# A change to a kernel

A Trainium2 kernel in Tile for eight cores. Each change is traced through the code before it is run; then its result is given, and at the end why.

## The inputs

From the reference program:

~~~python
kernel_name = 'mk_flamingo_gated_d2_seqx_r8_63ba83'
~~~

The reference program's inputs, by name, type and shape, before any split over the cores:

~~~text
x: bfloat16 [64, 64, 128]
ctx_1024: bfloat16 [64, 64, 128]
g_xattn: bfloat16 [2]
g_ffn: bfloat16 [2]
L0_xattn_Wq: bfloat16 [128, 128]
L0_xattn_bq: bfloat16 [128]
L0_xattn_Wk: bfloat16 [128, 128]
L0_xattn_bk: bfloat16 [128]
L0_xattn_Wv: bfloat16 [128, 128]
L0_xattn_bv: bfloat16 [128]
L0_ffn_centroids: bfloat16 [8, 128]
L0_ffn_ln_g: bfloat16 [8, 128]
L0_ffn_ln_b: bfloat16 [8, 128]
L0_ffn_w1: bfloat16 [8, 512, 128]
L0_ffn_b1: bfloat16 [8, 512]
L0_ffn_w2: bfloat16 [8, 128, 512]
L0_ffn_b2: bfloat16 [8, 128]
L1_xattn_Wq: bfloat16 [128, 128]
L1_xattn_bq: bfloat16 [128]
L1_xattn_Wk: bfloat16 [128, 128]
L1_xattn_bk: bfloat16 [128]
L1_xattn_Wv: bfloat16 [128, 128]
L1_xattn_bv: bfloat16 [128]
L1_ffn_wg_red: bfloat16 [16, 128]
L1_ffn_wg: bfloat16 [8, 16]
L1_ffn_w1: bfloat16 [8, 128, 512]
L1_ffn_b1: bfloat16 [8, 512]
L1_ffn_w2: bfloat16 [8, 512, 128]
L1_ffn_b2: bfloat16 [8, 128]
~~~

## The kernel

This version passes the check below.

~~~python
import math
import concourse.bass as bass
from concourse import mybir
ALL = ("core_a", "core_b", "hbm")
F32 = mybir.dt.float32
F16 = mybir.dt.float16
BF = mybir.dt.bfloat16
I32 = mybir.dt.int32
A = mybir.ActivationFunctionType
OP = mybir.AluOpType
AX = mybir.AxisListType
ET = mybir.EngineType
NT, E, C = 4, 8, 128
NS = E * C
EPS = 1e-5
def input_shard_spec():
    return {
        "x": (ALL, None, None),
        "ctx_1024": (ALL, None, None),
        "L0_ffn_w1": (ALL, None, None),
        "L0_ffn_w2": (ALL, None, None),
        "L0_ffn_ln_g": (ALL, None),
        "L0_ffn_ln_b": (ALL, None),
        "L0_ffn_b1": (ALL, None),
        "L1_ffn_w1": (ALL, None, None),
        "L1_ffn_w2": (ALL, None, None),
        "L1_ffn_b1": (ALL, None),
    }
def kernel(tc, ins, outs):
    nc = tc.nc
    v, s, g, pe = nc.vector, nc.scalar, nc.gpsimd, nc.tensor
    out = outs[0]
    with (
        tc.sbuf_pool(name="c", bufs=1) as cp,
        tc.sbuf_pool(name="w", bufs=3) as wp,
        tc.psum_pool(name="pm", bufs=2) as pm,
        tc.psum_pool(name="ph", bufs=3) as ph,
        tc.psum_pool(name="py", bufs=2) as py,
        tc.psum_pool(name="pacc", bufs=1) as pacc,
    ):
        def ct(shape, dt, name):
            return cp.tile(shape, dt, name=name)
        def bank(name):
            return pm.tile([128, 512], F32, name=name, tag="pm")
        def bank2(name):
            return ph.tile([128, 512], F32, name=name, tag="pp")
        tok = lambda ap: ap.rearrange("b s d -> (b s) d").rearrange("(T p j) d -> p T j d", p=128, j=2)
        xb = ct([128, NT, 128], BF, "xb")
        cb = ct([128, NT, 128], BF, "cb")
        w1n = ct([128, 4, 128], BF, "w1n")
        w2n = ct([128, 512], BF, "w2n")
        wqkv = ct([128, 6, 128], BF, "wqkv")
        cols = ct([128, 8], BF, "cols")
        gt = ct([128, 4], BF, "gt")
        bvb = ct([128, 2, 128], BF, "bvb")
        b1r = ct([1, 2, 512], BF, "b1r")
        cen = ct([8, 128], BF, "cen")
        wgr = ct([16, 128], BF, "wgr")
        wg = ct([8, 16], BF, "wg")
        b2b = ct([128, 2, E, 128], BF, "b2b")
        w1o = ct([128, 512], BF, "w1o")
        mine = ct([128, 2, 1024], BF, "mine")
        ident = ct([128, 128], BF, "ident")
        ones = ct([128, 128], BF, "ones")
        U = ct([128, 128], BF, "U")
        Cm = ct([128, 128], BF, "Cm")
        identh = ct([128, 128], F16, "identh")
        iotah = ct([128, NS], F16, "iotah")
        sli = ct([128, E], I32, "sli")
        slot = ct([128, E], F32, "slot")
        fi = ct([128, E], F32, "fi")
        rev = ct([128, NT, E], F32, "rev")
        ec = ct([128, NT, E], BF, "ec")
        eps1 = ct([128, 1], F32, "eps1")
        eps2 = ct([128, 1], F32, "eps2")
        one = ct([128, 1], F32, "one")
        negm = ct([128, 128], BF, "negm")
        posm = ct([128, 128], BF, "posm")
        lnsc = ct([128, 1], F32, "lnsc")
        glb = ct([128, 2], BF, "glb")
        gcol = ct([128, 1], F32, "gcol")
        b1h = ct([1, 2, 512], BF, "b1h")
        tg = ct([128, 4], F32, "tg")
        every = ct([128, 2, E, 1024], BF, "every")
        GT = ct([128, 2, 128], BF, "GT")
        u = ct([128, 2], BF, "u")
        wvT = ct([128, 2, 128], BF, "wvT")
        V = ct([128, 2, 4, 128], BF, "V")
        cT = ct([128, 2, 4, 64], BF, "cT")
        Kt = ct([128, 2, 2, 4, 64], BF, "Kt")
        UC = ct([128, 2, 2, 64], F32, "UC")
        gw = ct([128, 2, 2, E], BF, "gw")
        order = tc.manual_schedule(engines={ET.PE, ET.DVE, ET.Activation, ET.Pool, ET.SP})
        order.__enter__()
        nc.sync.dma_start(out=xb[:].rearrange("p (T j) d -> p T j d", j=2), in_=tok(ins["x"][:, :, :]))
        nc.scalar.dma_start(out=wqkv[:, 0, :], in_=ins["L0_xattn_Wq"][:, :])
        nc.sync.dma_start(out=wqkv[:, 1, :], in_=ins["L0_xattn_Wk"][:, :])
        nc.scalar.dma_start(out=cb[:].rearrange("p (T j) d -> p T j d", j=2), in_=tok(ins["ctx_1024"][:, :, :]))
        s.preload_act_table_set("natural_log_exp_and_others")
        nc.sync.dma_start(out=w1n[:], in_=ins["L0_ffn_w1"][0, :, :].rearrange("(p c) d -> p c d", c=4))
        nc.sync.dma_start(out=w2n[:], in_=ins["L0_ffn_w2"][0, :, :])
        nc.sync.dma_start(out=cols[:, 2:3], in_=ins["L0_ffn_ln_g"][:, :].rearrange("o d -> d o"))
        nc.sync.dma_start(out=wqkv[:, 2, :], in_=ins["L0_xattn_Wv"][:, :])
        nc.sync.dma_start(out=bvb[:, 0, :], in_=ins["L0_xattn_bv"][:].partition_broadcast(128))
        nc.sync.dma_start(out=cen[:], in_=ins["L0_ffn_centroids"][:, :])
        nc.sync.dma_start(out=wg[:], in_=ins["L1_ffn_wg"][:, :])
        nc.sync.dma_start(out=wgr[:], in_=ins["L1_ffn_wg_red"][:, :])
        nc.sync.dma_start(out=b2b[:, 0, :, :], in_=ins["L0_ffn_b2"][:, :].partition_broadcast(128))
        nc.sync.dma_start(out=wqkv[:, 3, :], in_=ins["L1_xattn_Wq"][:, :])
        nc.sync.dma_start(out=wqkv[:, 4, :], in_=ins["L1_xattn_Wk"][:, :])
        nc.sync.dma_start(out=wqkv[:, 5, :], in_=ins["L1_xattn_Wv"][:, :])
        nc.sync.dma_start(out=cols[:, 1:2], in_=ins["L1_xattn_bq"][:].unsqueeze(1))
        nc.sync.dma_start(out=bvb[:, 1, :], in_=ins["L1_xattn_bv"][:].partition_broadcast(128))
        nc.sync.dma_start(out=w1o[:], in_=ins["L1_ffn_w1"][0, :, :])
        nc.sync.dma_start(out=mine[:, 1, 512:1024], in_=ins["L1_ffn_w2"][0, :, :].rearrange("(p c) d -> p (c d)", c=4))
        nc.sync.dma_start(out=b1r[:, 1, :], in_=ins["L1_ffn_b1"][:, :])
        nc.sync.dma_start(out=b2b[:, 1, :, :], in_=ins["L1_ffn_b2"][:, :].partition_broadcast(128))
        v.memset(ones[:], 1.0)
        v.memset(eps1[:], EPS)
        v.memset(eps2[:], EPS * EPS)
        v.memset(one[:], 1.0)
        v.memset(lnsc[:], -0.5 * math.log(128.0))
        v.memset(negm[:], -1.0 / 128)
        v.memset(posm[:], 1.0 / 128)
        g.affine_select(out=ident[:], in_=ones[:], compare_op=OP.is_equal, fill=0.0, base=0, pattern=[[-1, 128]], channel_multiplier=1)
        g.dma_start(out=cols[:, 0:1], in_=ins["L0_xattn_bq"][:].unsqueeze(1))
        g.dma_start(out=cols[:, 3:4], in_=ins["L0_ffn_ln_b"][:, :].rearrange("o d -> d o"))
        g.dma_start(out=b1r[:, 0, :], in_=ins["L0_ffn_b1"][:, :])
        g.dma_start(out=gt[:, 0:2], in_=ins["g_xattn"][:].partition_broadcast(128))
        g.dma_start(out=gt[:, 2:4], in_=ins["g_ffn"][:].partition_broadcast(128))
        g.tensor_scalar(Cm[:], ident[:], -1.0 / 128, None, OP.add)
        g.tensor_tensor(glb[:, 0:1], cols[:, 3:4], cols[:, 2:3], OP.subtract)
        g.tensor_scalar(glb[:, 0:1], glb[:, 0:1], 1.0 / 128, None, OP.mult)
        g.tensor_copy(gcol[:], cols[:, 2:3])
        g.tensor_scalar(b1h[:, 0, :], b1r[:, 0, :], 1.0 / 128, None, OP.mult)
        g.affine_select(out=U[:], in_=ones[:], compare_op=OP.is_gt, fill=0.0, base=0, pattern=[[1, 128]], channel_multiplier=-1)
        g.iota(iotah[:], pattern=[[1, NS]], base=0, channel_multiplier=0, allow_small_or_imprecise_dtypes=True)
        def bank3(name):
            return py.tile([128, 512], F32, name=name, tag="py")
        def transposes(src, mk=None):
            pb = (mk or bank)("pm_t")[:].bitcast(BF)[:, 0:len(src) * 128].rearrange("p (a b) -> p a b", b=128)
            for i, a in enumerate(src):
                pe.transpose(pb[:, i, :], a, ident[:])
            return pb
        def halves(ap):
            return ap.rearrange("p (T j) d -> p j T d", j=2)
        def stats(st, mv, x, ts):
            for t in ts:
                v.bn_stats(st[:, t, :], x[:, t, :])
            for t in ts:
                v.bn_aggr(mv[:, t, :], st[:, t, :])
        def rsq(dst, src, mul, eps, bias=0.0):
            s.activation(dst, src, A.Ln, scale=mul, bias=eps)
            s.activation(dst, dst, A.Exp, scale=-0.5, bias=bias)
        def attn_weights_pe(l, mk):
            pg = mk("pm_g")
            pe.matmul(pg[:, 0:128], lhsT=wqkv[:, 3 * l + 1, :], rhs=wqkv[:, 3 * l, :], start=True, stop=True)
            pe.matmul(pg[:, 128:129], lhsT=wqkv[:, 3 * l + 1, :], rhs=cols[:, l:l + 1], start=True, stop=True)
            return pg
        def attn_weights(l, pg):
            gm = ct([128, 1], F32, f"gm{l}")
            v.reduce_sum(gm[:], pg[:, 0:128], axis=AX.X)
            v.tensor_scalar(gm[:], gm[:], -1.0 / 128, None, OP.mult)
            v.tensor_scalar(GT[:, l, :], pg[:, 0:128], gm[:], None, OP.add)
            v.tensor_copy(u[:, l:l + 1], pg[:, 128:129])
        def key_bias(l, mk, scale):
            pu = mk("pm_u")
            for T in range(2):
                for w in range(4):
                    pe.matmul(pu[32 * w:32 * w + 32, T * 64:T * 64 + 64], lhsT=u[:, l:l + 1].to_broadcast([128, 32]), rhs=cT[:, T, w, :], start=True, stop=True)
            s.activation(UC[:, l, :, :].rearrange("p T k -> p (T k)"), pu[:, 0:128], A.Identity, scale=scale)
        def values_t(l, mk):
            pt = transposes([wqkv[:, 3 * l + 2, :]], mk)
            s.copy(wvT[:, l, :], pt[:, 0, :])
        def values(l, mk):
            pv = mk("pm_v")
            pe.matmul(pv[:].rearrange("p (w d) -> p w d", w=4), lhsT=posm[:], rhs=bvb[:, l, :].unsqueeze(1).to_broadcast([128, 4, 128]), start=True, stop=False, skip_group_check=True)
            for T in range(2):
                for w in range(4):
                    pe.matmul(pv[64 * T:64 * T + 64, w * 128:(w + 1) * 128], lhsT=cT[:, T, w, :], rhs=wvT[:, l, :], start=False, stop=True, skip_group_check=True)
            s.copy(V[:, l, :, :].rearrange("p q d -> p (q d)"), pv[:])
        def scores(l, xT, j, mk):
            S = mk("pm_S")[:, 0:128].rearrange("p (T k) -> p T k", T=2)
            for T in range(2):
                for w in range(4):
                    pe.matmul(S[32 * w:32 * w + 32, T, :], lhsT=xT[:, j, T, 32 * w:32 * w + 32], rhs=Kt[:, l, T, w, :], start=True, stop=True)
            return S
        def nothing():
            pass
        def attend(l, x, S, r, name, fills):
            nm = ct([128, 2, 2], F32, name + "nm")
            Sd = ct([128, 2, 2, 64], F32, name + "Sd")
            Ex = ct([128, 2, 2, 64], BF, name + "E")
            sm = ct([128, 2, 2], F32, name + "sm")
            ETr = ct([128, 2, 128], BF, name + "ET")
            for j in range(2):
                for T in range(2):
                    t = 2 * T + j
                    v.scalar_tensor_tensor(Sd[:, j, T, :], S[j][:, T, :], r[:, t:t + 1], UC[:, l, T, :], OP.mult, OP.add)
                v.reduce_max(nm[:, j, :], Sd[:, j, :, :], axis=AX.X, negate=True)
            fills[0]()
            x2 = ct([128, NT, 128], BF, name + "x")
            x2b = x2
            for j in range(2):
                for T in range(2):
                    s.activation(Ex[:, j, T, :], Sd[:, j, T, :], A.Exp, bias=nm[:, j, T:T + 1], accum_out=sm[:, j, T:T + 1])
                pt = transposes([Ex[:, j, :, :].rearrange("p a b -> p (a b)")])
                s.copy(ETr[:, j, :], pt[:, 0, :])
                fills[1 + j]()
            for j in range(2):
                v.reciprocal(sm[:, j, :], sm[:, j, :])
                v.tensor_scalar(sm[:, j, :], sm[:, j, :], tg[:, l:l + 1], None, OP.mult)
                for T in range(2):
                    t = 2 * T + j
                    pO = (bank3 if j == 0 else bank2)("pO")
                    for w in range(4):
                        pe.matmul(pO[32 * w:32 * w + 32, 0:128],
                                  lhsT=ETr[64 * T:64 * T + 64, j, 32 * w:32 * w + 32],
                                  rhs=V[64 * T:64 * T + 64, l, w, :], start=True, stop=True,
                                  tile_position=(64 * T, 32 * w))
                    v.scalar_tensor_tensor(x2[:, t, :], pO[:, 0:128], sm[:, j, T:T + 1], x[:, t, :], OP.mult, OP.add)
            return x2, x2b
        def turn_half(xT, x_, j, mk):
            pt = transposes([x_[:, 2 * T + j, :] for T in range(2)], mk)
            s.copy(xT[:, j, :, :], pt)
        def share(l):
            with tc.collective(replica_groups=[list(range(8))], shared_outs=[every[:, l, :, :]], sems=1) as cc:
                (recv,) = cc.sems
                cc.remote_dma_broadcast_einops(every[:, l, :, :], mine[:, l, :], remote_sem=recv, repeat="R p f -> S p R f")
                cc.wait_inc(recv, 16, acquire=[every[:, l, :, :]])
        def split_gate(l, pu):
            v.tensor_copy(gw[:, l, 0, :], pu)
            v.tensor_tensor(gw[:, l, 1, :], pu, gw[:, l, 0, :], OP.subtract)
        def logits(l, xT):
            plg = bank("pm_lg")
            for j in range(2):
                for T in range(2):
                    t = 2 * T + j
                    for i in range(2):
                        pe.matmul(plg[:, t * 8:t * 8 + 8], lhsT=xT[:, j, T, :], rhs=gw[:, l, i, :], start=(i == 0), stop=(i == 1))
            return plg[:, 0:32].rearrange("p (t e) -> p t e", e=8)
        def route(lg, name, fill=nothing):
            mx = ct([128, NT], F32, name + "mx")
            v.reduce_max(mx[:], lg, axis=AX.X)
            d = ct([128, NT, E], F32, name + "d")
            v.tensor_tensor(d[:], lg, mx[:].unsqueeze(2).to_broadcast([128, NT, E]), OP.subtract)
            eq = ct([128, NT, E], F32, name + "eq")
            v.scalar_tensor_tensor(eq[:], d[:], 0.0, rev[:], OP.is_equal, OP.mult)
            m2 = ct([128, NT], F32, name + "m2")
            v.reduce_max(m2[:], eq[:], axis=AX.X)
            oh = ct([128, NT, E], BF, name + "oh")
            v.tensor_tensor(oh[:], eq[:], m2[:].unsqueeze(2).to_broadcast([128, NT, E]), OP.is_equal)
            pr = bank("pm_r")
            R = pr[:, 0:32].rearrange("p (t e) -> p t e", e=E)
            pe.matmul(R, lhsT=ones[:], rhs=ec[:], start=True, stop=False, skip_group_check=True)
            pe.matmul(R, lhsT=U[:], rhs=oh[:], start=False, stop=False, skip_group_check=True)
            for t in range(NT - 1):
                pe.matmul(R[:, t + 1:NT, :], lhsT=ones[:], rhs=oh[:, t, :].unsqueeze(1).to_broadcast([128, NT - 1 - t, E]), start=False, stop=(t == 2), skip_group_check=True)
            fill()
            g1 = ct([128, NT, E], F32, name + "g1")
            v.tensor_tensor(g1[:], R, oh[:], OP.mult)
            pos = ct([128, NT], F32, name + "pos")
            v.reduce_sum(pos[:], g1[:], axis=AX.X)
            return d, mx, oh, pos
        def ffn(l, xh, pos, name, func, fills):
            P = ct([128, NT, NS], BF, name + "P")
            xs = ct([128, NS], BF, name + "xs")
            posh = ct([128, NT], F16, name + "posh")
            prow = ct([128, 512], F16, name + "prow")
            PT = ct([128, E, 512], BF, name + "PT")
            ysb = ct([128, E, 128], BF, name + "y")
            def place(e):
                v.tensor_scalar(PT[:, e, :], prow[:], slot[:, e:e + 1], None, OP.is_equal)
            v.tensor_copy(posh[:], pos[:])
            pp = bank3("pm_p")
            for t in range(NT):
                pe.matmul(pp[:, t * 128:(t + 1) * 128], lhsT=posh[:, t:t + 1].to_broadcast([128, 128]), rhs=identh[:], start=True, stop=True)
            s.copy(prow[:], pp[:])
            px = [bank2("px") for _ in range(2)]
            for t in range(NT):
                v.tensor_scalar(P[:, t, :], iotah[:], pos[:, t:t + 1], None, OP.is_equal)
                for i in range(2):
                    pe.matmul(px[i][:], lhsT=xh[:, t, :], rhs=P[:, t, i * 512:i * 512 + 512], start=(t == 0), stop=(t == 3))
            fills.get("gather", nothing)()
            for e in range(4):
                place(e)
            s.activation(xs[:, 0:512], px[0][:], A.Identity, bias=one[:])
            v.tensor_scalar(xs[:, 512:1024], px[1][:], 1.0, None, OP.add)
            acc = pacc.tile([128, 512], F32, name="acc", tag="acc")
            W = every[:, l, :, :]
            hs, ys = {}, {}
            def hidden(e):
                hp = ph.tile([128, 4, 128], F32, name="pp", tag="pp")
                for c in range(4):
                    pe.matmul(hp[:, c, :], lhsT=W[:, e, c * 128:(c + 1) * 128], rhs=xs[:, e * C:(e + 1) * C], start=True, stop=True)
                hs[e] = wp.tile([128, 4, 128], BF, name="h", tag="h")
                s.activation(hs[e][:], hp[:], func)
            def down(e):
                q = e // 2
                if e % 2 == 0:
                    ys[q] = bank3("y")
                for c in range(4):
                    pe.matmul(ys[q][:, (e % 2) * 128:(e % 2) * 128 + 128], lhsT=hs[e][:, c, :], rhs=W[:, e, 512 + c * 128:512 + (c + 1) * 128], start=(c == 0), stop=(c == 3))
                if e % 2 == 1:
                    v.tensor_tensor(ysb[:, 2 * q:2 * q + 2, :], ys[q][:, 0:256].rearrange("p (a d) -> p a d", a=2), b2b[:, l, 2 * q:2 * q + 2, :], OP.add)
            def scatter(q):
                for t in (0, 2, 1, 3):
                    for e in (2 * q, 2 * q + 1):
                        pe.matmul(acc[:, t * 128:(t + 1) * 128], lhsT=PT[:, e, t * 128:(t + 1) * 128], rhs=ysb[:, e, :], start=(e == 0 and t == 0), stop=(e == 7), skip_group_check=True)
            hidden(0)
            hidden(1)
            hidden(2)
            for e in range(E):
                if e < 4:
                    place(4 + e)
                down(e)
                fills.get(e, nothing)()
                if e + 3 < E:
                    hidden(e + 3)
                if e % 2 == 0 and e > 1:
                    scatter(e // 2 - 1)
            fills.get("last", nothing)()
            scatter(3)
            return acc
        def normalised(x, mv, r, name):
            nb = ct([128, NT], F32, name + "nb")
            g.tensor_scalar(nb[:], mv[:, :, 0], -1.0, None, OP.mult)
            g.tensor_tensor(nb[:], nb[:], r[:], OP.mult)
            xh = ct([128, NT, 128], BF, name + "xh")
            for t in range(NT):
                s.activation(xh[:, t, :], x[:, t, :], A.Identity, scale=r[:, t:t + 1], bias=nb[:, t:t + 1])
            return xh
        st = ct([128, NT, 6], F32, "st")
        mv0 = ct([128, NT, 2], F32, "mv0")
        for t in range(NT):
            v.bn_stats(st[:, t, :], xb[:, t, :])
        x0T = ct([128, 2, 2, 128], BF, "x0T")
        turn_half(x0T, xb, 0, bank)
        turn_half(x0T, xb, 1, bank)
        pg = attn_weights_pe(0, bank2)
        attn_weights(0, pg)
        pts = [transposes([cb[:, 2 * T + j, :] for j in range(2)], mk) for T, mk in ((0, bank3), (1, bank2))]
        for T in range(2):
            (s.copy if T else v.tensor_copy)(cT[:, T, :, :].rearrange("p w (j i) -> p j w i", j=2), pts[T].rearrange("p j (w i) -> p j w i", w=4))
        for t in range(NT):
            v.bn_aggr(mv0[:, t, :], st[:, t, :])
        for T, mk in ((0, bank3), (1, bank2)):
            pk = mk("pm_k")
            pe.matmul(pk[:, 0:256], lhsT=GT[:, 0, :], rhs=cT[:, T, :, :].rearrange("p w k -> p (w k)"), start=True, stop=True)
            (s.copy if T else v.tensor_copy)(Kt[:, 0, T, :, :].rearrange("p w k -> p (w k)"), pk[:, 0:256])
        r0 = ct([128, NT], F32, "r0")
        rsq(r0[:], mv0[:, :, 1], 1.0, eps1[:], lnsc[:])
        key_bias(0, bank2, 128 ** -0.5)
        S = [scores(0, x0T, j, bank) for j in range(2)]
        values_t(0, bank2)
        w1raw = ct([128, 512], BF, "w1raw")
        w2v = w2n[:].rearrange("p (f c) -> p c f", c=4)
        cenT = ct([128, 8], BF, "cenT")
        values(0, bank2)
        pt1 = transposes([w1n[:, c, :] for c in range(4)], bank2)
        pt2 = transposes([w2v[:, c, :] for c in range(4)], bank2)
        pc1 = bank2("pm_c")
        pe.transpose(pc1[:].bitcast(BF)[:, 0:8], cen[:], ident[0:8, 0:8])
        def fill00():
            v.tensor_copy(cenT[:], pc1[:].bitcast(BF)[:, 0:8])
            s.activation(tg[:], gt[:], A.Exp, scale=2.0)
        def fill01():
            s.copy(w1raw[:], pt1.rearrange("p c f -> p (c f)"))
            v.tensor_scalar(tg[:], tg[:], 1.0, None, OP.add)
            v.reciprocal(tg[:], tg[:])
            v.tensor_scalar(tg[:], tg[:], -2.0, 1.0, OP.mult, OP.add)
        def fill02():
            s.copy(mine[:, 0, 512:1024].rearrange("p (c f) -> p c f", c=4), pt2)
            pc2 = bank("pm_c")
            pe.matmul(pc2[:, 0:8], lhsT=Cm[:], rhs=cenT[:], start=True, stop=True)
            split_gate(0, pc2[:, 0:8])
        x1, x1b = attend(0, xb, S, r0, "a0", (fill00, fill01, fill02))
        pd = bank3("pm_d")
        pe.matmul(pd[:], lhsT=glb[:, 0:1].to_broadcast([128, 128]), rhs=w1raw[:], start=True, stop=False)
        pe.matmul(pd[:].rearrange("p (c f) -> p c f", c=4), lhsT=ones[0:1, :], rhs=b1h[:, 0, :].rearrange("o (f c) -> o c f", c=4), start=False, stop=True)
        v.scalar_tensor_tensor(mine[:, 0, 0:512], w1raw[:], gcol[:], pd[:], OP.mult, OP.add)
        g.iota(sli[:], pattern=[[C, E]], base=0, channel_multiplier=1)
        g.tensor_copy(slot[:], sli[:])
        g.tensor_copy(fi[:], iotah[:, 0:E])
        g.tensor_scalar(rev[:], fi[:].unsqueeze(1).to_broadcast([128, NT, E]), -1.0, 8.0, OP.mult, OP.add)
        g.tensor_copy(ec[:], fi[:].unsqueeze(1).to_broadcast([128, NT, E]))
        g.tensor_copy(identh[:], ident[:])
        wgf = ct([8, 16], F32, "wgf")
        sq = ct([8, 16], F32, "sq")
        nrm = ct([8, 1], F32, "nrm")
        wgu = ct([8, 16], BF, "wgu")
        wguT = ct([16, 8], BF, "wguT")
        gu = ct([128, 2, 8], BF, "gu")
        g.tensor_copy(wgf[:], wg[:])
        g.tensor_tensor(sq[:], wgf[:], wgf[:], OP.mult)
        x1T = ct([128, 2, 2, 128], BF, "x1T")
        turn_half(x1T, x1b, 0, bank)
        turn_half(x1T, x1b, 1, bank)
        mv = ct([128, NT, 2], F32, "f0mv")
        stats(st, mv, x1, (0, 2, 1, 3))
        r1 = ct([128, NT], F32, "f0r1")
        r2 = ct([128, NT], F32, "f0r2")
        lg = logits(0, x1T)
        v.reduce_sum(nrm[:], sq[:], axis=AX.X)
        rsq(r2[:], mv[:, :, 1], 1.0 + EPS, eps2[:])
        xh = normalised(x1, mv, r2, "f0")
        rsq(r1[:], mv[:, :, 1], 1.0, eps1[:])
        v.tensor_scalar(nrm[:], nrm[:], 1e-8, None, OP.max)
        s.activation(nrm[:], nrm[:], A.Ln)
        s.activation(nrm[:], nrm[:], A.Exp, scale=-0.5)
        d, mx, oh, pos = route(lg, "f0")
        al = ct([128, NT], F32, "al")
        r1g = ct([128, NT], F32, "r1g")
        base = ct([128, NT, 128], F32, "base")
        g.tensor_scalar(r1g[:], r1[:], tg[:, 2:3], None, OP.mult)
        g.tensor_tensor(al[:], mx[:], r1[:], OP.mult)
        share(0)
        for t in range(NT):
            g.tensor_scalar(base[:, t, :], x1[:, t, :], mv[:, t, 0:1], r1g[:, t:t + 1], OP.subtract, OP.mult)
        g.tensor_tensor(base[:], base[:], x1[:], OP.add)
        g.tensor_scalar(b1h[:, 1, :], b1r[:, 1, :], 1.0 / 128, None, OP.mult)
        L = {}
        def gather_fill():
            L["pd"] = bank("pm_d")
            pe.matmul(L["pd"][:], lhsT=negm[:], rhs=w1o[:], start=True, stop=False)
            pe.matmul(L["pd"][:], lhsT=ones[0:1, :], rhs=b1h[:, 1, :], start=False, stop=True)
            L["pg"] = attn_weights_pe(1, bank)
            s.activation(al[:], al[:], A.Exp, scale=-1.0)
        def f0():
            v.tensor_scalar(wgu[:], wgf[:], nrm[:], None, OP.mult)
            v.tensor_scalar(al[:], al[:], 1.0, None, OP.add)
        def f1():
            pd1 = L["pd"]
            v.tensor_tensor(mine[:, 1, 0:512].rearrange("p (c f) -> p c f", c=4), w1o[:].rearrange("p (f c) -> p c f", c=4), pd1[:].rearrange("p (f c) -> p c f", c=4), OP.add)
        def f3():
            attn_weights(1, L["pg"])
            L["pc"] = bank("pm_c")
            pe.transpose(L["pc"][:].bitcast(BF)[0:16, 0:8], wgu[:], ident[0:8, 0:8])
            v.tensor_copy(wguT[:], L["pc"][:].bitcast(BF)[0:16, 0:8])
        def f5():
            L["pu"] = bank("pm_c")
            pe.matmul(L["pu"][:, 0:8], lhsT=wgr[:], rhs=wguT[:], start=True, stop=True)
            v.tensor_copy(gu[:, 0, :], L["pu"][:, 0:8])
            v.tensor_tensor(gu[:, 1, :], L["pu"][:, 0:8], gu[:, 0, :], OP.subtract)
            v.reciprocal(al[:], al[:])
            v.tensor_scalar(al[:], al[:], tg[:, 2:3], None, OP.mult)
        def last():
            pk = bank("pm_k")
            pe.matmul(pk[:], lhsT=GT[:, 1, :], rhs=cT[:].rearrange("p T w k -> p (T w k)"), start=True, stop=True)
            s.copy(Kt[:, 1, :, :, :].rearrange("p T w k -> p (T w k)"), pk[:])
            key_bias(1, bank2, 1.0)
            values_t(1, bank2)
        acc = ffn(0, xh, pos, "f0", A.Relu, {"gather": gather_fill, 0: f0, 1: f1, 3: f3, 5: f5, "last": last})
        pu = bank("pm_c")
        for i in range(2):
            pe.matmul(pu[:, 0:8], lhsT=Cm[:], rhs=gu[:, i, :], start=(i == 0), stop=(i == 1))
        split_gate(1, pu[:, 0:8])
        share(1)
        values(1, bank2)
        x2 = ct([128, NT, 128], BF, "x2")
        x2b = x2
        x2T = ct([128, 2, 2, 128], BF, "x2T")
        mv = ct([128, NT, 2], F32, "a1mv")
        ra = ct([128, NT], F32, "a1r")
        tj = lambda ap, j: ap.rearrange("p (T j) -> p j T", j=2)[:, j, :]
        S = []
        for j in range(2):
            for T in range(2):
                t = 2 * T + j
                v.scalar_tensor_tensor(x2[:, t, :], acc[:, t * 128:(t + 1) * 128], al[:, t:t + 1], base[:, t, :], OP.mult, OP.add)
            stats(st, mv, x2, (j, 2 + j))
            turn_half(x2T, x2b, j, bank)
            rsq(tj(ra[:], j), tj(mv[:, :, 1], j), 1.0, eps1[:])
            S.append(scores(1, x2T, j, bank2))
        x3, x3b = attend(1, x2, S, ra, "a1", (nothing,) * 3)
        x3T = ct([128, 2, 2, 128], BF, "x3T")
        turn_half(x3T, x3b, 0, bank)
        turn_half(x3T, x3b, 1, bank)
        mv = ct([128, NT, 2], F32, "f1mv")
        stats(st, mv, x3, (0, 2, 1, 3))
        r1 = ct([128, NT], F32, "f1r1")
        rsq(r1[:], mv[:, :, 1], 1.0, eps1[:])
        lg = logits(1, x3T)
        xh = normalised(x3, mv, r1, "f1")
        d, mx, oh, pos = route(lg, "f1")
        sc = ct([128, NT], F32, "sc")
        ex = ct([128, NT, E], F32, "ex")
        g.tensor_tensor(ex[:], d[:], r1[:].unsqueeze(2).to_broadcast([128, NT, E]), OP.mult)
        s.activation(ex[:], ex[:], A.Exp)
        s.preload_act_table_set("gelu_and_others")
        def f0():
            v.reduce_sum(sc[:], ex[:], axis=AX.X)
        def f1():
            v.reciprocal(sc[:], sc[:])
            v.tensor_scalar(sc[:], sc[:], tg[:, 3:4], None, OP.mult)
        acc = ffn(1, xh, pos, "f1", A.Gelu, {0: f0, 1: f1})
        xo = ct([128, NT, 128], BF, "xo")
        allx = ct([128, 2, 8, 256], BF, "allx")
        ov = out[:, :, :].rearrange("b s d -> (b s) d").rearrange("(r T p j) d -> p T r j d", p=128, T=2, j=2)
        for t in range(NT):
            v.scalar_tensor_tensor(xo[:, t, :], acc[:, t * 128:(t + 1) * 128], sc[:, t:t + 1], x3[:, t, :], OP.mult, OP.add)
        with tc.collective(replica_groups=[list(range(8))], shared_outs=[allx[:]], sems=2) as cc:
            for T in range(2):
                cc.remote_dma_broadcast_einops(allx[:, T, :, :], xo[:, 2 * T:2 * T + 2, :].rearrange("p j d -> p (j d)"), remote_sem=cc.sems[T], repeat="R p f -> S p R f")
            for T in range(2):
                cc.wait_inc(cc.sems[T], 16, acquire=[allx[:, T, :, :]])
        for T in range(2):
            for r in range(0, 8, 4):
                (nc.sync if r == 0 else nc.scalar).dma_start(out=ov[:, T, r:r + 4, :, :], in_=allx[:, T, r:r + 4, :].rearrange("p r (j d) -> p r j d", j=2))
        order.__exit__(None, None, None)
~~~

## The check

Each version is built for the chip and then run in the instruction-level simulator with its race detector on. The run must end, and the outputs must be finite and agree with the reference within bounds. A version can fail by a data race, a semaphore race, a deadlock, NaN or inf, wrong values, a read of memory that it has not written, or a refusal by the build. The simulator fills memory that was never written with NaN and refuses most reads of bytes that still belong to an earlier tile. Tile gives a tile its slot at its first write; tiles of one tag take their slots in the order in which the code first writes them, while other ready work may be reordered; a deadlock over slots is found when the kernel is built.

## Change 1, to the kernel above

~~~diff
--- before.py
+++ after.py
@@ -79,7 +79,6 @@
         lnsc = ct([128, 1], F32, "lnsc")
         glb = ct([128, 2], BF, "glb")
         gcol = ct([128, 1], F32, "gcol")
-        b1h = ct([1, 2, 512], BF, "b1h")
         tg = ct([128, 4], F32, "tg")
         every = ct([128, 2, E, 1024], BF, "every")
         GT = ct([128, 2, 128], BF, "GT")
@@ -132,7 +131,6 @@
         g.tensor_tensor(glb[:, 0:1], cols[:, 3:4], cols[:, 2:3], OP.subtract)
         g.tensor_scalar(glb[:, 0:1], glb[:, 0:1], 1.0 / 128, None, OP.mult)
         g.tensor_copy(gcol[:], cols[:, 2:3])
-        g.tensor_scalar(b1h[:, 0, :], b1r[:, 0, :], 1.0 / 128, None, OP.mult)
         g.affine_select(out=U[:], in_=ones[:], compare_op=OP.is_gt, fill=0.0, base=0, pattern=[[1, 128]], channel_multiplier=-1)
         g.iota(iotah[:], pattern=[[1, NS]], base=0, channel_multiplier=0, allow_small_or_imprecise_dtypes=True)
         def bank3(name):
@@ -170,14 +168,15 @@
                     pe.matmul(pu[32 * w:32 * w + 32, T * 64:T * 64 + 64], lhsT=u[:, l:l + 1].to_broadcast([128, 32]), rhs=cT[:, T, w, :], start=True, stop=True)
             s.activation(UC[:, l, :, :].rearrange("p T k -> p (T k)"), pu[:, 0:128], A.Identity, scale=scale)
         def values_t(l, mk):
-            pt = transposes([wqkv[:, 3 * l + 2, :]], mk)
-            s.copy(wvT[:, l, :], pt[:, 0, :])
+            return transposes([wqkv[:, 3 * l + 2, :]], mk)
         def values(l, mk):
             pv = mk("pm_v")
             pe.matmul(pv[:].rearrange("p (w d) -> p w d", w=4), lhsT=posm[:], rhs=bvb[:, l, :].unsqueeze(1).to_broadcast([128, 4, 128]), start=True, stop=False, skip_group_check=True)
             for T in range(2):
                 for w in range(4):
                     pe.matmul(pv[64 * T:64 * T + 64, w * 128:(w + 1) * 128], lhsT=cT[:, T, w, :], rhs=wvT[:, l, :], start=False, stop=True, skip_group_check=True)
+            return pv
+        def values_copy(l, pv):
             s.copy(V[:, l, :, :].rearrange("p q d -> p (q d)"), pv[:])
         def scores(l, xT, j, mk):
             S = mk("pm_S")[:, 0:128].rearrange("p (T k) -> p T k", T=2)
@@ -187,29 +186,33 @@
             return S
         def nothing():
             pass
+        def warm(n):
+            heat = pacc.tile([128, 512], F32, name="heat", tag="acc")
+            for _ in range(n):
+                pe.matmul(heat[:, 0:128], lhsT=ident[:], rhs=ident[:], start=True, stop=True)
         def attend(l, x, S, r, name, fills):
             nm = ct([128, 2, 2], F32, name + "nm")
             Sd = ct([128, 2, 2, 64], F32, name + "Sd")
             Ex = ct([128, 2, 2, 64], BF, name + "E")
             sm = ct([128, 2, 2], F32, name + "sm")
             ETr = ct([128, 2, 128], BF, name + "ET")
+            x2 = ct([128, NT, 128], BF, name + "x")
             for j in range(2):
                 for T in range(2):
                     t = 2 * T + j
                     v.scalar_tensor_tensor(Sd[:, j, T, :], S[j][:, T, :], r[:, t:t + 1], UC[:, l, T, :], OP.mult, OP.add)
                 v.reduce_max(nm[:, j, :], Sd[:, j, :, :], axis=AX.X, negate=True)
-            fills[0]()
-            x2 = ct([128, NT, 128], BF, name + "x")
-            x2b = x2
             for j in range(2):
                 for T in range(2):
-                    s.activation(Ex[:, j, T, :], Sd[:, j, T, :], A.Exp, bias=nm[:, j, T:T + 1], accum_out=sm[:, j, T:T + 1])
+                    s.activation(Ex[:, j, T, :], Sd[:, j, T, :], A.Exp, bias=nm[:, j, T:T + 1])
+                fills[j]()
                 pt = transposes([Ex[:, j, :, :].rearrange("p a b -> p (a b)")])
-                s.copy(ETr[:, j, :], pt[:, 0, :])
-                fills[1 + j]()
+                v.tensor_copy(ETr[:, j, :], pt[:, 0, :])
+                fills[2 + j]()
+            v.reduce_sum(sm[:], Ex[:], axis=AX.X)
+            v.reciprocal(sm[:], sm[:])
+            v.tensor_scalar(sm[:], sm[:], tg[:, l:l + 1], None, OP.mult)
             for j in range(2):
-                v.reciprocal(sm[:, j, :], sm[:, j, :])
-                v.tensor_scalar(sm[:, j, :], sm[:, j, :], tg[:, l:l + 1], None, OP.mult)
                 for T in range(2):
                     t = 2 * T + j
                     pO = (bank3 if j == 0 else bank2)("pO")
@@ -219,7 +222,7 @@
                                   rhs=V[64 * T:64 * T + 64, l, w, :], start=True, stop=True,
                                   tile_position=(64 * T, 32 * w))
                     v.scalar_tensor_tensor(x2[:, t, :], pO[:, 0:128], sm[:, j, T:T + 1], x[:, t, :], OP.mult, OP.add)
-            return x2, x2b
+            return x2
         def turn_half(xT, x_, j, mk):
             pt = transposes([x_[:, 2 * T + j, :] for T in range(2)], mk)
             s.copy(xT[:, j, :, :], pt)
@@ -233,6 +236,7 @@
             v.tensor_tensor(gw[:, l, 1, :], pu, gw[:, l, 0, :], OP.subtract)
         def logits(l, xT):
             plg = bank("pm_lg")
+            warm(3)
             for j in range(2):
                 for T in range(2):
                     t = 2 * T + j
@@ -248,6 +252,7 @@
             v.scalar_tensor_tensor(eq[:], d[:], 0.0, rev[:], OP.is_equal, OP.mult)
             m2 = ct([128, NT], F32, name + "m2")
             v.reduce_max(m2[:], eq[:], axis=AX.X)
+            warm(16)
             oh = ct([128, NT, E], BF, name + "oh")
             v.tensor_tensor(oh[:], eq[:], m2[:].unsqueeze(2).to_broadcast([128, NT, E]), OP.is_equal)
             pr = bank("pm_r")
@@ -271,6 +276,7 @@
             ysb = ct([128, E, 128], BF, name + "y")
             def place(e):
                 v.tensor_scalar(PT[:, e, :], prow[:], slot[:, e:e + 1], None, OP.is_equal)
+            warm(6)
             v.tensor_copy(posh[:], pos[:])
             pp = bank3("pm_p")
             for t in range(NT):
@@ -282,10 +288,13 @@
                 for i in range(2):
                     pe.matmul(px[i][:], lhsT=xh[:, t, :], rhs=P[:, t, i * 512:i * 512 + 512], start=(t == 0), stop=(t == 3))
             fills.get("gather", nothing)()
-            for e in range(4):
+            for e in range(2):
                 place(e)
-            s.activation(xs[:, 0:512], px[0][:], A.Identity, bias=one[:])
+            for i in range(2):
+                s.activation(xs[:, i * 256:i * 256 + 256], px[0][:, i * 256:i * 256 + 256], A.Identity, bias=one[:])
             v.tensor_scalar(xs[:, 512:1024], px[1][:], 1.0, None, OP.add)
+            place(2)
+            place(3)
             acc = pacc.tile([128, 512], F32, name="acc", tag="acc")
             W = every[:, l, :, :]
             hs, ys = {}, {}
@@ -324,8 +333,7 @@
             return acc
         def normalised(x, mv, r, name):
             nb = ct([128, NT], F32, name + "nb")
-            g.tensor_scalar(nb[:], mv[:, :, 0], -1.0, None, OP.mult)
-            g.tensor_tensor(nb[:], nb[:], r[:], OP.mult)
+            v.scalar_tensor_tensor(nb[:], mv[:, :, 0], -1.0, r[:], OP.mult, OP.mult)
             xh = ct([128, NT, 128], BF, name + "xh")
             for t in range(NT):
                 s.activation(xh[:, t, :], x[:, t, :], A.Identity, scale=r[:, t:t + 1], bias=nb[:, t:t + 1])
@@ -339,46 +347,46 @@
         turn_half(x0T, xb, 1, bank)
         pg = attn_weights_pe(0, bank2)
         attn_weights(0, pg)
+        for t in range(NT):
+            v.bn_aggr(mv0[:, t, :], st[:, t, :])
         pts = [transposes([cb[:, 2 * T + j, :] for j in range(2)], mk) for T, mk in ((0, bank3), (1, bank2))]
         for T in range(2):
             (s.copy if T else v.tensor_copy)(cT[:, T, :, :].rearrange("p w (j i) -> p j w i", j=2), pts[T].rearrange("p j (w i) -> p j w i", w=4))
-        for t in range(NT):
-            v.bn_aggr(mv0[:, t, :], st[:, t, :])
+        r0 = ct([128, NT], F32, "r0")
+        rsq(r0[:], mv0[:, :, 1], 1.0, eps1[:], lnsc[:])
+        pt1 = transposes([w1n[:, c, :] for c in range(4)], bank)
         for T, mk in ((0, bank3), (1, bank2)):
             pk = mk("pm_k")
             pe.matmul(pk[:, 0:256], lhsT=GT[:, 0, :], rhs=cT[:, T, :, :].rearrange("p w k -> p (w k)"), start=True, stop=True)
             (s.copy if T else v.tensor_copy)(Kt[:, 0, T, :, :].rearrange("p w k -> p (w k)"), pk[:, 0:256])
-        r0 = ct([128, NT], F32, "r0")
-        rsq(r0[:], mv0[:, :, 1], 1.0, eps1[:], lnsc[:])
         key_bias(0, bank2, 128 ** -0.5)
-        S = [scores(0, x0T, j, bank) for j in range(2)]
-        values_t(0, bank2)
+        ptv = values_t(0, bank2)
+        S = [scores(0, x0T, j, mk) for j, mk in ((0, bank3), (1, bank))]
+        s.copy(wvT[:, 0, :], ptv[:, 0, :])
         w1raw = ct([128, 512], BF, "w1raw")
         w2v = w2n[:].rearrange("p (f c) -> p c f", c=4)
         cenT = ct([128, 8], BF, "cenT")
-        values(0, bank2)
-        pt1 = transposes([w1n[:, c, :] for c in range(4)], bank2)
+        s.copy(w1raw[:], pt1.rearrange("p c f -> p (c f)"))
+        pv = values(0, bank2)
         pt2 = transposes([w2v[:, c, :] for c in range(4)], bank2)
-        pc1 = bank2("pm_c")
-        pe.transpose(pc1[:].bitcast(BF)[:, 0:8], cen[:], ident[0:8, 0:8])
+        pd = bank3("pm_d")
+        pe.matmul(pd[:], lhsT=glb[:, 0:1].to_broadcast([128, 128]), rhs=w1raw[:], start=True, stop=False)
+        pe.matmul(pd[:].rearrange("p (c f) -> p c f", c=4), lhsT=posm[0:1, :], rhs=b1r[:, 0, :].rearrange("o (f c) -> o c f", c=4), start=False, stop=True)
         def fill00():
-            v.tensor_copy(cenT[:], pc1[:].bitcast(BF)[:, 0:8])
+            values_copy(0, pv)
+        def fill01():
             s.activation(tg[:], gt[:], A.Exp, scale=2.0)
-        def fill01():
-            s.copy(w1raw[:], pt1.rearrange("p c f -> p (c f)"))
+            s.copy(mine[:, 0, 512:1024].rearrange("p (c f) -> p c f", c=4), pt2)
+        def fill02():
+            v.scalar_tensor_tensor(mine[:, 0, 0:512], w1raw[:], gcol[:], pd[:], OP.mult, OP.add)
+        def fill03():
             v.tensor_scalar(tg[:], tg[:], 1.0, None, OP.add)
             v.reciprocal(tg[:], tg[:])
             v.tensor_scalar(tg[:], tg[:], -2.0, 1.0, OP.mult, OP.add)
-        def fill02():
-            s.copy(mine[:, 0, 512:1024].rearrange("p (c f) -> p c f", c=4), pt2)
-            pc2 = bank("pm_c")
-            pe.matmul(pc2[:, 0:8], lhsT=Cm[:], rhs=cenT[:], start=True, stop=True)
-            split_gate(0, pc2[:, 0:8])
-        x1, x1b = attend(0, xb, S, r0, "a0", (fill00, fill01, fill02))
-        pd = bank3("pm_d")
-        pe.matmul(pd[:], lhsT=glb[:, 0:1].to_broadcast([128, 128]), rhs=w1raw[:], start=True, stop=False)
-        pe.matmul(pd[:].rearrange("p (c f) -> p c f", c=4), lhsT=ones[0:1, :], rhs=b1h[:, 0, :].rearrange("o (f c) -> o c f", c=4), start=False, stop=True)
-        v.scalar_tensor_tensor(mine[:, 0, 0:512], w1raw[:], gcol[:], pd[:], OP.mult, OP.add)
+        x1 = x1b = attend(0, xb, S, r0, "a0", (fill00, fill01, fill02, fill03))
+        pc1 = bank("pm_c")
+        pe.transpose(pc1[:].bitcast(BF)[:, 0:8], cen[:], ident[0:8, 0:8])
+        s.copy(cenT[:], pc1[:].bitcast(BF)[:, 0:8])
         g.iota(sli[:], pattern=[[C, E]], base=0, channel_multiplier=1)
         g.tensor_copy(slot[:], sli[:])
         g.tensor_copy(fi[:], iotah[:, 0:E])
@@ -393,6 +401,7 @@
         gu = ct([128, 2, 8], BF, "gu")
         g.tensor_copy(wgf[:], wg[:])
         g.tensor_tensor(sq[:], wgf[:], wgf[:], OP.mult)
+        share(0)
         x1T = ct([128, 2, 2, 128], BF, "x1T")
         turn_half(x1T, x1b, 0, bank)
         turn_half(x1T, x1b, 1, bank)
@@ -400,31 +409,32 @@
         stats(st, mv, x1, (0, 2, 1, 3))
         r1 = ct([128, NT], F32, "f0r1")
         r2 = ct([128, NT], F32, "f0r2")
+        pc2 = bank3("pm_c")
+        pe.matmul(pc2[:, 0:8], lhsT=Cm[:], rhs=cenT[:], start=True, stop=True)
+        split_gate(0, pc2[:, 0:8])
         lg = logits(0, x1T)
         v.reduce_sum(nrm[:], sq[:], axis=AX.X)
         rsq(r2[:], mv[:, :, 1], 1.0 + EPS, eps2[:])
+        v.tensor_scalar(nrm[:], nrm[:], 1e-8, None, OP.max)
         xh = normalised(x1, mv, r2, "f0")
         rsq(r1[:], mv[:, :, 1], 1.0, eps1[:])
-        v.tensor_scalar(nrm[:], nrm[:], 1e-8, None, OP.max)
         s.activation(nrm[:], nrm[:], A.Ln)
         s.activation(nrm[:], nrm[:], A.Exp, scale=-0.5)
         d, mx, oh, pos = route(lg, "f0")
         al = ct([128, NT], F32, "al")
         r1g = ct([128, NT], F32, "r1g")
         base = ct([128, NT, 128], F32, "base")
-        g.tensor_scalar(r1g[:], r1[:], tg[:, 2:3], None, OP.mult)
-        g.tensor_tensor(al[:], mx[:], r1[:], OP.mult)
-        share(0)
         for t in range(NT):
             g.tensor_scalar(base[:, t, :], x1[:, t, :], mv[:, t, 0:1], r1g[:, t:t + 1], OP.subtract, OP.mult)
         g.tensor_tensor(base[:], base[:], x1[:], OP.add)
-        g.tensor_scalar(b1h[:, 1, :], b1r[:, 1, :], 1.0 / 128, None, OP.mult)
         L = {}
         def gather_fill():
             L["pd"] = bank("pm_d")
             pe.matmul(L["pd"][:], lhsT=negm[:], rhs=w1o[:], start=True, stop=False)
-            pe.matmul(L["pd"][:], lhsT=ones[0:1, :], rhs=b1h[:, 1, :], start=False, stop=True)
+            pe.matmul(L["pd"][:], lhsT=posm[0:1, :], rhs=b1r[:, 1, :], start=False, stop=True)
             L["pg"] = attn_weights_pe(1, bank)
+            v.tensor_scalar(r1g[:], r1[:], tg[:, 2:3], None, OP.mult)
+            v.tensor_tensor(al[:], mx[:], r1[:], OP.mult)
             s.activation(al[:], al[:], A.Exp, scale=-1.0)
         def f0():
             v.tensor_scalar(wgu[:], wgf[:], nrm[:], None, OP.mult)
@@ -449,14 +459,15 @@
             pe.matmul(pk[:], lhsT=GT[:, 1, :], rhs=cT[:].rearrange("p T w k -> p (T w k)"), start=True, stop=True)
             s.copy(Kt[:, 1, :, :, :].rearrange("p T w k -> p (T w k)"), pk[:])
             key_bias(1, bank2, 1.0)
-            values_t(1, bank2)
+            ptv = values_t(1, bank2)
+            s.copy(wvT[:, 1, :], ptv[:, 0, :])
         acc = ffn(0, xh, pos, "f0", A.Relu, {"gather": gather_fill, 0: f0, 1: f1, 3: f3, 5: f5, "last": last})
         pu = bank("pm_c")
         for i in range(2):
             pe.matmul(pu[:, 0:8], lhsT=Cm[:], rhs=gu[:, i, :], start=(i == 0), stop=(i == 1))
         split_gate(1, pu[:, 0:8])
         share(1)
-        values(1, bank2)
+        pv1 = values(1, bank2)
         x2 = ct([128, NT, 128], BF, "x2")
         x2b = x2
         x2T = ct([128, 2, 2, 128], BF, "x2T")
@@ -472,7 +483,7 @@
             turn_half(x2T, x2b, j, bank)
             rsq(tj(ra[:], j), tj(mv[:, :, 1], j), 1.0, eps1[:])
             S.append(scores(1, x2T, j, bank2))
-        x3, x3b = attend(1, x2, S, ra, "a1", (nothing,) * 3)
+        x3 = x3b = attend(1, x2, S, ra, "a1", (lambda: values_copy(1, pv1), nothing, nothing, nothing))
         x3T = ct([128, 2, 2, 128], BF, "x3T")
         turn_half(x3T, x3b, 0, bank)
         turn_half(x3T, x3b, 1, bank)
~~~

### Trace

1. Hunks in diff order.
 - `b1h` loses its tile and its first Pool write.
 - `values_t` returns its PSUM bank; `values` returns `pv`; a new `values_copy` does the evacuation to `V`.
 - New `warm(n)`: a `heat` tile in `pacc`, tag "acc" (one slot), `n` matmuls of `ident` by `ident`.
 - `attend`: `accum_out` is dropped, `sm` comes from one `v.reduce_sum`, the `ETr` copy moves to DVE, four fills, one return value.
 - `logits`, `route` and `ffn` call `warm(3)`, `warm(16)`, `warm(6)`.
 - `ffn`: `place` order changes and `xs[:, 0:512]` is made in two halves.
 - `normalised`: `nb` by one DVE instruction.
 - Layer 0 setup: `pt1` on tag "pm", `S` on "py" and "pm", `pd` before `attend`; fills rearranged.
 - `share(0)` moves up; `pc2` goes to "py"; the `nrm` maximum moves up.
 - The writes of `r1g` and `al` move into `gather_fill` on DVE; the second `b1h` write goes.
 - Layer 1 callers follow the new signatures.

2. `b1h`: does any read survive? The two readers were the bias matmuls of `pd` and `L["pd"]`. They now use `lhsT=posm[0:1, :]` with `rhs=b1r[:, 0, :]` and `b1r[:, 1, :]`. `posm` is 1/128 in bf16, exact, and multiplies the row by the same factor as before. Shapes are [1,128] and [1,512] on one partition. No `b1h` is left.

3. `warm` and the single "acc" slot. First-write order is heat(3), heat(16), heat(6), acc for layer 0, then the same for layer 1. `heat` has no reader, so its last use is its last matmul on PE. Does the layer 1 `heat` in `logits(1, ...)` meet a live `acc`? The readers of the layer 0 `acc` are the four `x2` instructions on DVE. PE reaches that `heat` only after the transposes of `x3`, which depend on those `x2`; no cycle. Each matmul starts its own group in the bank, and `acc` opens with `start` at e=0, t=0. Values and slots hold.

4. `attend` reductions. `sm` is [128,2,2] and `Ex` [128,2,2,64] bf16; summing over X gives the right shape into F32. It reads all of `Ex` after both `j` trips of ACT. `tg` is needed at the next `tensor_scalar`; for layer 0, `fill03` runs at j=1 (`fills[2 + j]`), before it in DVE order. `fills[0]` is `values_copy(0, pv)`, before any `pO` matmul reads `V`. With four fills, indices 0, 1, 2, 3 are all hit.

5. Layer 0 PSUM slots. "ph", three slots: `pg` 0, `pts[1]` 1, `pk` 2, `pu` 0, `ptv` 1, `pv` 2, `pt2` 0, then `pO` of j=1 in 1 and 2. Slot 1 is freed by the `wvT` copy, issued on ACT before the exponentials, and slot 2 by `fill00`.
 "py", two slots: `pts[0]` 0, `pk` 1, `S[0]` 0, `pd` 1, `pO` 0 and 1. `pd` is released by `fill02` on DVE, ahead of the `pO` readers.
 "pm": `pt1` follows the two `x0T` banks, then `S[1]`, then `Ex` transposes. `pt1` is freed by the `w1raw` copy, earlier on ACT; `S[1]` by the first DVE loop. Does the `pd` matmul wait for something behind it? It needs `w1raw`, whose ACT copy needs only `pt1`, earlier on PE. No deadlock.

6. The split `xs` copies: i=0 covers columns 0:256, i=1 covers 256:512, both from `px[0]`. `place(0..3)` still precede `place(4 + e)` and every `scatter`. `PT` is whole.

7. `share(0)` earlier: it sends `mine[:, 0, :]`. Columns 512:1024 are written in `fill01` and 0:512 in `fill02`, both traced earlier, so the dependency is recorded. `gw` for layer 0 is written by `split_gate(0, ...)` before `logits(0, x1T)`, and `cenT` is copied from `pc1` before `pc2`. Fine.

8. `r1g` and `al`: who writes them before the first read? The only write of `r1g` now is `v.tensor_scalar(r1g[:], r1[:], tg[:, 2:3], None, OP.mult)` in `gather_fill`. That function is invoked by `fills.get("gather", nothing)()` inside `ffn`, and `acc = ffn(0, ...)` stands well below. Between `route` and that call stands the unchanged loop `g.tensor_scalar(base[:, t, :], x1[:, t, :], mv[:, t, 0:1], r1g[:, t:t + 1], OP.subtract, OP.mult)`, with t = 0, 1, 2, 3 reading columns 0 to 3 of `r1g`. No instruction traced before it writes any byte of `r1g`. `cp` has `bufs=1` and each name is its own tile, so no earlier tile of that name lends a value.

9. Could the DVE write still be ordered ahead of the Pool read? Dependencies follow trace order: the Pool read comes first, so the later DVE write is a write after read and must wait for it. The manual schedule also keeps each engine's order. On every schedule the read sees unwritten bytes; moreover the slot is given only at the first write, which lies after the read.

10. `al` by contrast: its product with `mx` is traced right before `s.activation(al[:], al[:], A.Exp, scale=-1.0)` in the same function, and `f0`, `f5` follow. That one closes. `nb` on DVE takes `r` from ACT earlier in trace order; also closed.

11. Consequence of step 8 if the read were let through: NaN would go from `r1g` into `base`, then `x2`. The unwritten read comes before any such NaN value, and it is certain. The remaining changes hold up in steps 2 to 7. The forecast is failure by a read of a tile never yet written, at the first `base` instruction on Pool; a NaN report or a complaint about the missing slot would be a later or alternative face of the same fault.

Verdict before the run: it reads memory that it has not written, or goes out of bounds (chance of passing: 3 in 100).

### Result

The version read memory that it had not written, or went out of bounds.

~~~text
concourse.bass_interp.WorkerFailure: Worker process crashed during simulation: 1 (exit code 1), 7 (exit code 1)
Worker 1 raised RuntimeError: Attempt to read data for sbuf tensor r1g_469 (id: 83) accessed memory that's uninitialized
(The other workers' errors are in this exception's `raised`, and on stderr.)
~~~

## Trying a fix

Step 8 found it: `r1g_469` (id 83) is the `r1g` that the `base` loop reads before `gather_fill` writes it. The repair must trace the DVE write before that loop. `al` has no such early reader and stays in `gather_fill`.

~~~diff
--- before.py
+++ after.py
@@ -425,4 +425,5 @@
         r1g = ct([128, NT], F32, "r1g")
         base = ct([128, NT, 128], F32, "base")
+        v.tensor_scalar(r1g[:], r1[:], tg[:, 2:3], None, OP.mult)
         for t in range(NT):
             g.tensor_scalar(base[:, t, :], x1[:, t, :], mv[:, t, 0:1], r1g[:, t:t + 1], OP.subtract, OP.mult)
@@ -434,5 +435,4 @@
             pe.matmul(L["pd"][:], lhsT=posm[0:1, :], rhs=b1r[:, 1, :], start=False, stop=True)
             L["pg"] = attn_weights_pe(1, bank)
-            v.tensor_scalar(r1g[:], r1[:], tg[:, 2:3], None, OP.mult)
             v.tensor_tensor(al[:], mx[:], r1[:], OP.mult)
             s.activation(al[:], al[:], A.Exp, scale=-1.0)
~~~

All four columns of `r1g` are now written before the Pool loop, and the loop waits for DVE. The inputs `r1` and `tg` are complete by then, and the write needs nothing later in program order, so it adds no cycle. It takes no new space. The remaining risk is a second fault hidden behind the crash, in the PSUM rotation or the earlier `share(0)`; a recount of the slots finds none. Chance of passing: 90 in 100.

The patched version passed the check.

The run confirms that writing `r1g` on DVE before the `base` loop removes the unwritten read; the patched version was not run on a chip. The patch cures the fault with a true read after write. It gives up only the place of that write in `gather_fill`. Moving the loop and the `base` addition into `gather_fill`, after the write, would also order the reads after it. The PSUM recount was not tested alone.

## Why change 1 failed

The deciding rule comes from the code and the check: dependencies follow traced order, so a write traced after a read supplies nothing to it and is only a write after read. Before change 1, the Pool instruction `g.tensor_scalar(r1g[:], r1[:], tg[:, 2:3], None, OP.mult)` stood above the `base` loop and protected it.

On a chip (not run) stale SBUF bytes would scale `base`, which feeds `x2`: harm, from the code.

The trace in hindsight. Step 8 decided the case by looking for the writer of `r1g` ahead of its four reads, and step 9 closed the alternative that the DVE write might still be ordered first. Both hold.

Slots recounted in step 5 agree: `pv` in 2, `pt2` in 0, `pd` in 1. The warm order 3, 16, 6, then `acc`, agrees too.

Step 11 forecast the unwritten read and named a missing slot or NaN only as other faces; the message reports the uninitialized read. The patched version keeps `warm`, the early `share(0)` and the new PSUM tags, so its pass supports the closings of steps 2 to 7, in the simulator only.

To carry over. When a tile's only write is moved into a callback that runs later, list every reader of that tile and check that each is traced after the write itself, whether inside the callback or after its call, including unchanged lines on another engine.
